# A change to a kernel

A Trainium2 kernel in raw Bass. Each change is traced through the code before it is run; then its result is given, and at the end why.

## The inputs

The reference program's inputs, by name, type and shape:

~~~text
x: float32 [4, 256, 128]
ctx_1024: float32 [4, 256, 128]
mask_BxSxS2_ik0: int32 [4, 256, 256]
L0_xattn_w_q: float32 [128, 128]
L0_xattn_w_k: float32 [128, 128]
L0_xattn_w_v: float32 [128, 128]
L0_xattn_w_o: float32 [128, 128]
L0_xattn_b_o: float32 [128]
L0_ffn_gate_w: float32 [32, 128]
L0_ffn_gate_bias: float32 [32]
L0_ffn_expert_gate: float32 [32, 64, 128]
L0_ffn_expert_up: float32 [32, 64, 128]
L0_ffn_expert_down: float32 [32, 128, 64]
L0_ffn_shared_gate: float32 [128, 128]
L0_ffn_shared_up: float32 [128, 128]
L0_ffn_shared_down: float32 [128, 128]
~~~

## The kernel

This version passes the check below. Parts that the changes do not touch are left out, as marked.

~~~python
from contextlib import ExitStack
import numpy as np
import concourse.bass as bass
from concourse import mybir
F32 = mybir.dt.float32
F32R = mybir.dt.float32r
BF16 = mybir.dt.bfloat16
I32 = mybir.dt.int32
ALU = mybir.AluOpType
ACT = mybir.ActivationFunctionType
AX = mybir.AxisListType
P = 128
B, S, D = 4, 256, 128
H, DK = 16, 8
T = B * S
NC = T // P
QC = S // P
PAIRS = H // 2
PARTS = 3
BLOCKS = 6
STACK = BLOCKS * DK
STACKM = STACK + PARTS
HALFP = P // 2
VW = 32
VSLOT = VW // 2
E, I = 32, 64
NG, GE = 4, 8
TOPK = 8
FF = E * I + 2 * I
NI = FF // P
HALF = T // 2
HC = HALF // P
MASKED = -float(2**30)
QSCALE = float(1.0 / np.sqrt(np.float32(DK)))
EPS = 1e-5
ROUTED_SCALING = 2.5
FILL = -3.0e38
TAKEN = 3.0e38
PART_RING = 4
WB_RING = 3
LAG = 3
PIECES = 4
AHEAD = 12
KSPANS = [(0, S), (S, S), (2 * S, 2 * S)]
QSPANS = [(b * S, S) for b in range(B)]
def build(nc, x, ctxT, wqT, wkT, wvT, woT, bo, maskq, maskT, gwT, gbias, wgT, wuT, wdT,
          ident, identb, ones, qk_dram, m_dram, w_dram, outT):
    with ExitStack() as ctx:
        def sb(name, shape, dt):
            return ctx.enter_context(nc.sbuf_tensor(name, shape, dt))
        def sb_twice(first, then):
            with ExitStack() as early:
                before = [early.enter_context(nc.sbuf_tensor(*t)) for t in first]
            return before, [sb(*t) for t in then]
        def psum(name, shape, dt=F32):
            return ctx.enter_context(nc.psum_tensor(name, shape, dt))
        def sem(name):
            return ctx.enter_context(nc.semaphore(name))
# ... lines 59 to 63 left out
        idb_sb = sb("idb_sb", [P, P], BF16)
        m_sb = sb("m_sb", [P, 2, B, QC, S], I32)
        mq_sb, mt_sb = m_sb[:, 0], m_sb[:, 1]
        biasq = sb("biasq", [P, B, QC, S], BF16)
# ... lines 68 to 77 left out
        xnT = sb("xnT", [P, T], F32)
        stack = sb("stack", [P, PAIRS, 2, T], BF16)
        vs = sb("vs", [P, NC, H, VW], F32)
        def vs_of(u):
            return vs[:, :, :, :].rearrange("p c (g u j) w -> p (c g) u j w", u=2, j=4)[:, :, u]
        sums = sb("sums", [P, 2, QC, S], F32)
        top = sb("top", [P, B, QC, H], F32)
        top_rest = sb("top_rest", [P, QC, H], F32)
        ntop = sb("ntop", [P, QC, PARTS, H], BF16)
        ntopT = sb("ntopT", [PARTS * H, 2, S], BF16)
        (prob,), (gate, gu, hid, hidh, hidl) = sb_twice(
            [("prob", [P, 4, 2, QC, S], F32)],
            [("gate", [P, 3, HALF], F32), ("gu", [P, 2, HALF], F32), ("hid", [P, 3, HALF], F32),
             ("hidh", [P, PART_RING, HALF], F32R), ("hidl", [P, PART_RING, HALF], F32R)])
        (ctxT_sb, qp, kp, rest_q, rest_k, wq_sb, wk_sb, wv_sb), (wdh, wdl, eneg, wfin) = sb_twice(
# ... lines 93 to 138 left out
        t_ps = psum("t_ps", [P, 2, 512])
        o_ps = psum("o_ps", [P, 512])
        m_ps = psum("m_ps", [P, 512])
        m_psb = m_ps[:, :].bitcast(BF16)
# ... lines 143 to 145 left out
        d_mq = [sem(f"loaded_maskq{b}") for b in range(B)]
        d_mt = [sem(f"loaded_maskT{b}") for b in range(B)]
        d_gw, d_gb, d_wg, d_wu, d_wd, d_ones = (sem(f"loaded_{n}") for n in ("gw", "gb", "wg", "wu", "wd", "ones"))
        q_out = [sem(f"q_parts_in_dram{b}") for b in range(B)]
        k_out = [sem(f"k_parts_in_dram{i}") for i in range(len(KSPANS))]
        stack_in = [sem(f"stacks_loaded{b}") for b in range(B)]
        m_out = [sem(f"maxima_in_dram{b}") for b in range(B)]
        m_in = [sem(f"maxima_loaded{b}") for b in range(B)]
        pool_set = sem("pool_set")
        bo_added = sem("bo_added")
        biasq_ready = sem("biasq_ready")
        biast_ready = sem("biast_ready")
        var_ready = sem("var_ready")
        rstd_ready = sem("rstd_ready")
# ... lines 160 to 162 left out
        k_ps, q_ps = sem("k_ps"), sem("q_ps")
        k_high, q_high = sem("k_high"), sem("q_high")
        k_rest, q_rest = sem("k_rest"), sem("q_rest")
        k_low, q_low = sem("k_low"), sem("q_low")
        v_ps = sem("v_ps")
        v_ready = sem("v_ready")
        dve_step = sem("dve_step")
        s_ready = sem("s_ready")
        top_ready = sem("top_ready")
        ntop_ready = sem("ntop_ready")
        ntopT_ready = sem("ntopT_ready")
# ... lines 174 to 177 left out
        m_written = sem("m_written")
        m_read = sem("m_read")
# ... lines 180 to 196 left out
        gu_ready = sem("gu_ready")
        hid_ready, hidh_ready, hidl_ready = sem("hid_ready"), sem("hidh_ready"), sem("hidl_ready")
        wd_split = sem("wd_split")
        down_done = sem("down_done")
        yT_ready = sem("yT_ready")
        stored = sem("stored")
        uses = [("xnT", 0), ("xnT", 1), ("ntop", 0), ("xnT", 2), ("xnT", 3)]
        for b in range(B):
            if b == B - 1:
                uses += [("eneg", 0)]
            if b >= 1:
                uses += [("o", b - 1, 1), ("on", b - 1), ("proj", b - 1)]
            if b + 1 < B:
                uses += [("ntop", b + 1)]
            uses += [("o", b, 0)]
            if b == B - 1:
                uses += [("wT", 0)]
            if b >= 1:
                uses += [("xn2T", b - 1), ("logit", b - 1)]
        uses += [("o", B - 1, 1), ("on", B - 1), ("proj", B - 1), ("xn2T", B - 1), ("logit", B - 1),
                 ("eneg", 1), ("wT", 1)]
        def use(*key):
            return uses.index(tuple(key))
        pair_col = [(b, p) for b in range(B) for p in range(PAIRS)]
        NP = len(pair_col)
        def chunk_of(k):
            f, i = divmod(k, NI)
            c = (i - f) % NI
            return f, c, (f * (NI - 1) + c if c < NI - 1 else None)
        LAST = NP - AHEAD
        def t_bank(n, j):
            place = (n - LAST) % 3 if n >= LAST else 2
            return t_ps[:, j, :] if place == 2 else s_ps[:, 2 * place + j, :]
        def gu_bank(r, k):
            return s_ps[:, 2 * r + k % 3, :] if k % 3 < 2 else t_ps[:, r, :]
        step_of = {chunk_of(k)[2]: k for k in range(2 * NI)}
        def span_of(b):
            return min(b, len(KSPANS) - 1)
        def k_place(i):
            return t_ps[:, 0, 0:KSPANS[i][1]]
        def q_place(b):
            return t_ps[:, 1, 0:S] if b < B - 1 else o_ps[:, 0:S]
        block = ctx.enter_context(nc.Block())
        @block.sync
        def _(sp):
            xv = x.rearrange("(c p) d -> p c d", p=P)
            sp.dma_start(x_sb[:, 0:QC, :], xv[:, 0:QC, :]).then_inc(d_x, 16)
            sp.dma_start(mq_sb[:, 0, :, :], maskq[0].rearrange("(c p) k -> p c k", p=P)).then_inc(d_mq[0], 16)
# ... lines 245 to 248 left out
            sp.dma_start(x_sb[:, QC:NC, :], xv[:, QC:NC, :]).then_inc(d_xrest, 16)
            def to_dram(which, parts, span, part, count, block, times, out):
                t0, n = span
                src = parts[:, part:part + count, t0:t0 + n]
                if times > 1:
                    src = src.broadcast_to([P, times, n])
                sp.dma_start(qk_dram[block:block + count * times, :, which, t0:t0 + n].rearrange("c r t -> r c t"),
                             src).then_inc(out, 16)
            def k_to_dram(i):
                sp.wait_ge(k_low, i + 1)
                for block, count in ((0, 3), (3, 2), (5, 1)):
                    to_dram(1, kp, KSPANS[i], 0, count, block, 1, k_out[i])
            def q_to_dram(i):
                sp.wait_ge(q_high, 2 * i + 1)
                to_dram(0, qp, QSPANS[i], 0, 1, 0, 3, q_out[i])
                sp.wait_ge(q_high, 2 * i + 2)
                to_dram(0, qp, QSPANS[i], 1, 1, 3, 2, q_out[i])
                sp.wait_ge(q_low, i + 1)
                to_dram(0, qp, QSPANS[i], 2, 1, 5, 1, q_out[i])
            def stacks_back(b):
                t0, n = QSPANS[b]
                sp.wait_ge(k_out[span_of(b)], 48)
                sp.wait_ge(q_out[b], 48)
                src = qk_dram.rearrange("c (d j p) w t -> j (c d) (p w) t", d=DK, j=2)
                for j in range(2):
                    sp.dma_start(stack[HALFP * j:HALFP * j + STACK, :, :, t0:t0 + n].rearrange("r p w t -> r (p w) t"),
                                 src[j, :, :, t0:t0 + n]).then_inc(stack_in[b], 16)
            sp.dma_start(wv_sb[:, :], wvT).then_inc(d_wv, 16)
            sp.dma_start(idb_sb[:, :], identb).then_inc(d_idb, 16)
            k_to_dram(0)
            sp.dma_start(ctxT_sb[:, S:T], ctxT[:, S:T]).then_inc(d_ctxrest, 16)
            sp.dma_start(mq_sb[:, 1, :, :], maskq[1].rearrange("(c p) k -> p c k", p=P)).then_inc(d_mq[1], 16)
            q_to_dram(0)
            stacks_back(0)
            k_to_dram(1)
            q_to_dram(1)
            stacks_back(1)
            for b in range(B):
                sp.wait_ge(ntopT_ready, b + 1)
                sp.dma_start(m_dram[b], ntopT[:, b % 2, :]).then_inc(m_out[b], 16)
                sp.wait_ge(m_out[b], 16)
                src = m_dram[b].rearrange("(c p j) t -> j c p t", c=PARTS, j=2)
                for j in range(2):
                    sp.dma_start(stack[HALFP * j + STACK:HALFP * j + STACKM, :, 0, b * S:(b + 1) * S],
                                 src[j]).then_inc(m_in[b], 16)
                if b == 0:
                    k_to_dram(2)
                    for late in range(2, B):
                        q_to_dram(late)
                        stacks_back(late)
            def store(f):
                sp.wait_ge(yT_ready, f + 1)
                sp.dma_start(outT[:, f * HALF:(f + 1) * HALF], yT[:, f * HALF:(f + 1) * HALF]).then_inc(stored, 16)
# ... lines 302 to 319 left out
        def _(pool):
            nc.gpsimd.memset(minus_half[:, :], -0.5).then_inc(pool_set, 1)
            pool.wait_ge(pool_set, 1)
            for n, (a, e) in enumerate(((0, QC), (QC, NC))):
                pool.wait_ge(var_ready, n + 1)
# ... lines 325 to 334 left out
            for b in range(2, B):
                pool.wait_ge(d_mq[b], 16)
                nc.gpsimd.tensor_scalar(biasq[:, b, :, :], mq_sb[:, b, :, :], 0.0, MASKED,
                                        ALU.is_equal, ALU.mult).then_inc(biasq_ready, 1)
            pool.dma_start(w_sb[:, :], wgT).then_inc(d_wg, 16)
            for b in range(B):
                pool.wait_ge(d_mt[b], 16)
                nc.gpsimd.tensor_scalar(biast[:, b, :, :], mt_sb[:, b, :, :], 0.0, MASKED,
                                        ALU.is_equal, ALU.mult).then_inc(biast_ready, 1)
            pool.dma_start(bo_sb[:, :], bo.partition_broadcast(P)).then_inc(d_bo, 16)
            pool.dma_start(wo_sb[:, :], woT).then_inc(d_wo, 16)
            pool.dma_start(gw_sb[:, :], gwT).then_inc(d_gw, 16)
            pool.dma_start(gb_sb[:, :], gbias.partition_broadcast(P)).then_inc(d_gb, 16)
            pool.wait_ge(d_bo, 16)
            pool.wait_ge(xn_ready, NC)
            for c in range(NC):
                last = nc.gpsimd.tensor_tensor(xb_sb[:, c, :], x_sb[:, c, :], bo_sb[:, :], ALU.add)
            last.then_inc(bo_added, 1)
            pool.wait_ge(d_gw, 16)
            nc.gpsimd.tensor_copy(gwh[:, :], gw_sb[:, :]).then_inc(gw_split, 1)
            pool.wait_ge(gw_split, 1)
            nc.gpsimd.tensor_tensor(gwl[:, :], gw_sb[:, :], gwh[:, :].bitcast(F32), ALU.subtract).then_inc(gw_split, 1)
            def rstd2_step(b):
                pool.wait_ge(var2_ready, b + 1)
                cs = slice(QC * b, QC * b + QC)
                nc.gpsimd.tensor_tensor(rstd2[:, cs], vareps2[:, cs], minus_half[:, cs], ALU.pow).then_inc(rstd2_ready, 1)
            for r, (hi, lo) in enumerate(((wgh, wgl), (wuh, wul))):
                pool.wait_ge(w_rounded, PIECES * (r + 1))
                nc.gpsimd.tensor_tensor(lo[:, :], w_sb[:, :], hi[:, :].bitcast(F32), ALU.subtract).then_inc(w_split, 1)
                if r == 0:
                    pool.wait_ge(m_in[1], 32)
                    pool.wait_ge(w_split, 1)
                    pool.dma_start(w_sb[:, :], wuT).then_inc(d_wu, 16)
                    pool.wait_ge(biasq_ready, B)
                    pool.wait_ge(biast_ready, B)
                    pool.dma_start(wd_sb[:, :, :], wdT.rearrange("(c p) d -> p c d", p=P)).then_inc(d_wd, 16)
                    rstd2_step(0)
            rstd2_step(1)
            pool.wait_ge(wd_split, PIECES)
            nc.gpsimd.tensor_tensor(wdl[:, :, :], wd_sb[:, :, :], wdh[:, :, :].bitcast(F32),
                                    ALU.subtract).then_inc(wd_split, 1)
            rstd2_step(2)
            for k in range(2 * NI):
                if k == 5:
                    rstd2_step(3)
                pool.wait_ge(hidh_ready, k + 1)
                nc.gpsimd.tensor_tensor(hidl[:, k % PART_RING, :], hid[:, k % 3, :],
                                        hidh[:, k % PART_RING, :].bitcast(F32), ALU.subtract).then_inc(hidl_ready, 1)
        @block.tensor
        def _(pe):
            def m_use(*key):
                n = use(*key)
                if n:
                    pe.wait_ge(m_read, n)
            def k_proj(i):
                t0, n = KSPANS[i]
                if i:
                    pe.wait_ge(d_ctxrest, 16)
                    pe.wait_ge(k_rest, i)
                nc.tensor.matmul(k_place(i), wk_sb[:, :], ctxT_sb[:, t0:t0 + n],
                                 start=True, stop=True).then_inc(k_ps, 1)
            def x_transposes(i):
                t0, n = QSPANS[i]
                m_use("xnT", i)
                pe.wait_ge(xn_ready, (t0 + n) // P)
                for c in range(n // P):
                    last = nc.tensor.transpose(m_ps[:, c * P:(c + 1) * P], xn[:, t0 // P + c, :], id_sb[:, :])
                last.then_inc(m_written, 1)
            def q_proj(i):
                t0, n = QSPANS[i]
                pe.wait_ge(xnT_ready, i + 1)
                if i == B - 1:
                    pe.wait_ge(v_ready, 4)
                elif i:
                    pe.wait_ge(q_rest, i)
                nc.tensor.matmul(q_place(i), wq_sb[:, :], xnT[:, t0:t0 + n],
                                 start=True, stop=True).then_inc(q_ps, 1)
            def keep_warm(count):
                pe.wait_ge(v_ready, 4)
                for _ in range(count):
                    nc.tensor.matmul(o_ps[:, :], idb_sb[:, :], biasq[:, 0, :, :], start=True, stop=True)
            def v_proj(i):
                pe.wait_ge(v_ready if i else d_wv, 2 * i if i else 16)
                for c in range(4):
                    last = nc.tensor.matmul(o_ps[:, c * P:(c + 1) * P],
                                            ctxT_sb[:, (4 * i + c) * P:(4 * i + c + 1) * P], wv_sb[:, :],
                                            start=True, stop=True)
                last.then_inc(v_ps, 1)
            def scores(n):
                b, p = pair_col[n]
                t0 = b * S
                r = 2 * (n % 2)
                if n >= 2:
                    pe.wait_ge(top_ready, n - 1)
                if p == 0:
                    pe.wait_ge(biasq_ready, b + 1)
                    pe.wait_ge(stack_in[b], 32)
                heads = 2 if n < AHEAD else 1
                for j in range(heads):
                    nc.tensor.matmul(s_ps[:, r + j, :], idb_sb[:, :], biasq[:, b, :, :],
                                     start=True, stop=False, skip_group_check=True)
                for c in range(QC):
                    for j in range(2):
                        rows = slice(HALFP * j, HALFP * j + STACK)
                        last = nc.tensor.matmul(s_ps[:, r + j, c * S:(c + 1) * S],
                                                stack[rows, p, 0, t0 + c * P:t0 + (c + 1) * P],
                                                stack[rows, p, 1, t0:t0 + S],
                                                start=(j >= heads and c == 0), stop=True, skip_group_check=True)
                last.then_inc(s_ready, 1)
            def scores_t(n):
                b, p = pair_col[n]
                t0 = b * S
                if n == 0:
                    pe.wait_ge(k_rest, len(KSPANS))
                    pe.wait_ge(q_rest, B - 1)
                    pe.wait_ge(d_ones, 32)
                if p == 0:
                    pe.wait_ge(biast_ready, b + 1)
                    pe.wait_ge(m_in[b], 32)
                def mask(j):
                    if n >= LAST + 2:
                        pe.wait_ge(p_ready, 2 * (n - 3) + j + 1)
                    elif n >= LAST:
                        pe.wait_ge(top_ready, n - LAST + NP - 1)
                    elif n >= 1:
                        pe.wait_ge(p_ready, 2 * (n - 1) + j + 1)
                    nc.tensor.matmul(t_bank(n, j), idb_sb[:, :], biast[:, b, :, :],
                                     start=True, stop=False, skip_group_check=True)
                def product(j, c):
                    rows = slice(HALFP * j, HALFP * j + STACKM)
                    return nc.tensor.matmul(t_bank(n, j)[:, c * S:(c + 1) * S],
                                            stack[rows, p, 1, t0 + c * P:t0 + (c + 1) * P],
                                            stack[rows, p, 0, t0:t0 + S],
                                            start=False, stop=True, skip_group_check=True)
                if n + AHEAD < NP:
                    mask(0)
                    mask(1)
                    product(0, 0)
                    product(1, 0)
                    product(0, 1).then_inc(t_ready, 1)
                    product(1, 1).then_inc(t_ready, 1)
                else:
                    for j in range(2):
                        mask(j)
                        product(j, 0)
                        product(j, 1).then_inc(t_ready, 1)
            def pv(q):
                b, g, u = q // 4, q // 2 % 2, q % 2
                pe.wait_ge(p_ready, 4 * q + 4)
                if q == 0:
                    pe.wait_ge(v_ready, 4)
                    pe.wait_ge(q_rest, B)
                    pe.wait_ge(pool_set, 2)
                if b >= 1 and u == 0:
                    pe.wait_ge(oT_ready, 2 * (b - 1) + g + 1)
                for c in range(QC):
                    for j in range(4):
                        n = 2 * q + j // 2
                        last = nc.tensor.matmul(o_ps[VW * j:VW * (j + 1), g * S:(g + 1) * S],
                                                vs[:, QC * b + c, 8 * g + 4 * u + j, :],
                                                prob[:, n % 4, j % 2, c, :],
                                                start=(u == 0 and c == 0), stop=(u == 1 and c == QC - 1),
                                                skip_group_check=True)
                last.then_inc(pv_done, 1)
            def ntop_transpose(b):
                m_use("ntop", b)
                pe.wait_ge(ntop_ready, b + 1)
                for c in range(QC):
                    last = nc.tensor.transpose(m_psb[0:PARTS * H, c * P:(c + 1) * P], ntop[:, c, :, :], idb_sb[:, :])
                last.then_inc(m_written, 1)
            def o_transpose(b, half):
                m_use("o", b, half)
                pe.wait_ge(oT_ready, 2 * b + half + 1)
                for c in range(QC):
                    last = nc.tensor.transpose(m_ps[:, c * P:(c + 1) * P], oT[:, half, c * P:(c + 1) * P], id_sb[:, :])
                last.then_inc(m_written, 1)
            def on_transpose(b):
                m_use("on", b)
                pe.wait_ge(o_ready, 2 * b + 2)
                for c in range(QC):
                    last = nc.tensor.transpose(m_ps[:, c * P:(c + 1) * P], o_sb[:, QC * b + c, :], id_sb[:, :])
                last.then_inc(m_written, 1)
            def out_proj(b):
                m_use("proj", b)
                pe.wait_ge(onT_ready, b + 1)
                if b == 0:
                    pe.wait_ge(d_wo, 16)
                for c in range(QC):
                    last = nc.tensor.matmul(m_ps[:, c * P:(c + 1) * P], onT[:, c * P:(c + 1) * P], wo_sb[:, :],
                                            start=True, stop=True)
                last.then_inc(m_written, 1)
            def xn2_transpose(b):
                m_use("xn2T", b)
# ... lines 528 to 548 left out
            def w_transpose(f):
                m_use("wT", f)
                pe.wait_ge(wfin_ready, f + 1)
                for c in range(HC):
                    last = nc.tensor.transpose(m_ps[0:E, c * P:(c + 1) * P], wfin[:, c, :], id_sb[:, :])
                last.then_inc(m_written, 1)
            def y_bank(f):
                return o_ps if f == 0 else m_ps
# ... lines 557 to 566 left out
            def gate_up(k):
# ... lines 568 to 576 left out
                for r, (hi, lo, ready, free) in enumerate(((wgh, wgl, g_ready, gate_ready),
# ... lines 578 to 582 left out
                    nc.tensor.matmul(out, hi[:, w], xl[:, t], start=False, stop=False)
                    nc.tensor.matmul(out, lo[:, w], xh[:, t], start=False, stop=True).then_inc(ready, 1)
            def down(k):
                f, c, _ = chunk_of(k)
# ... lines 587 to 593 left out
                nc.tensor.matmul(out, wdh[:, c, :], l, start=False, stop=(k % NI == NI - 1),
                                 skip_group_check=True).then_inc(down_done, 1)
            pe.wait_ge(d_wk, 16)
            pe.wait_ge(d_ctx, 16)
# ... lines 598 to 602 left out
            k_proj(1)
            v_proj(0)
            x_transposes(1)
            k_proj(2)
            q_proj(1)
            pe.wait_ge(d_idb, 16)
            for n in range(AHEAD - 1):
                scores(n)
                if n == PAIRS + 1:
                    ntop_transpose(0)
                    v_proj(1)
                    x_transposes(2)
                    q_proj(2)
            keep_warm(12)
            x_transposes(3)
            keep_warm(4)
            q_proj(3)
            late = {0: (AHEAD - 1,), 1: (AHEAD,), 2: (AHEAD + 1, AHEAD + 2)}
            for n in range(NP):
                b, p = pair_col[n]
                if n not in late and n + AHEAD < NP:
                    scores(n + AHEAD)
                scores_t(n)
                for m in late.get(n, ()):
                    scores(m)
                if n >= 2 and n % 2 == 0:
                    pv(n // 2 - 1)
                if (b, p) == (B - 1, 0):
                    eneg_transpose(0)
                if b >= 1 and p == 1:
                    o_transpose(b - 1, 1)
                if b >= 1 and p == 2:
                    on_transpose(b - 1)
                if b >= 1 and p == 3:
                    out_proj(b - 1)
                if p == 4 and b + 1 < B:
                    ntop_transpose(b + 1)
                if p == 5:
                    o_transpose(b, 0)
                if (b, p) == (B - 1, 6):
                    w_transpose(0)
                if b >= 1 and p == 6:
                    xn2_transpose(b - 1)
                if b >= 1 and p == 7:
                    logits(b - 1)
            gate_up(0)
# ... lines 649 to 663 left out
        def _(act):
            def high_part(i, ps, place, span, parts, high, scale):
                t0, n = span
                act.wait_ge(ps, i + 1)
                nc.scalar.activation(parts[:, 0, t0:t0 + n], place, ACT.Copy, scale=scale).then_inc(high, 1)
            def mid_part(i, span, parts, high, rest_ready, rest):
                t0, n = span
                act.wait_ge(rest_ready, i + 1)
                nc.scalar.activation(parts[:, 1, t0:t0 + n], rest[:, 0:n], ACT.Copy).then_inc(high, 1)
            def v_copy(i):
                act.wait_ge(v_ps, i + 1)
                for u in range(2):
                    src = o_ps[:, :].rearrange("p (c u j d) -> p c u j d", u=2, j=4, d=DK)[:, :, u]
                    nc.scalar.activation(vs_of(u)[:, 8 * i:8 * i + 8, :, u * VSLOT:u * VSLOT + DK], src,
                                         ACT.Copy).then_inc(v_ready, 1)
            def xnT_copy(i):
                t0, n = QSPANS[i]
                act.wait_ge(m_written, use("xnT", i) + 1)
                nc.scalar.activation(xnT[:, t0:t0 + n], m_ps[:, 0:n], ACT.Copy).then_inc(m_read, 1)
                act.wait_ge(m_read, use("xnT", i) + 1)
                act.sem_inc(xnT_ready, 1)
            def ntopT_copy(b):
                act.wait_ge(m_written, use("ntop", b) + 1)
                if b >= 2:
                    act.wait_ge(m_out[b - 2], 16)
                nc.scalar.activation(ntopT[:, b % 2, :], m_psb[0:PARTS * H, 0:S], ACT.Copy).then_inc(m_read, 1)
                act.wait_ge(m_read, use("ntop", b) + 1)
                act.sem_inc(ntopT_ready, 1)
            def exp(n):
                if n >= 4:
                    act.wait_ge(pv_done, (n - 4) // 2 + 1)
                for j in range(2):
                    act.wait_ge(t_ready, 2 * n + j + 1)
                    nc.scalar.activation(prob[:, n % 4, j, :, :].rearrange("p c q -> p (c q)"), t_bank(n, j),
                                         ACT.Exp).then_inc(p_ready, 1)
            def oT_copy(h):
                act.wait_ge(pv_done, 2 * h + 2)
                if h >= 2:
                    act.wait_ge(m_written, use("o", h // 2 - 1, h % 2) + 1)
                nc.scalar.activation(oT[:, h % 2, :], o_ps[:, h % 2 * S:(h % 2 + 1) * S], ACT.Copy).then_inc(oT_ready, 1)
            def onT_copy(b):
                act.wait_ge(m_written, use("on", b) + 1)
                nc.scalar.activation(onT[:, :], m_ps[:, 0:S], ACT.Copy).then_inc(m_read, 1)
                act.wait_ge(m_read, use("on", b) + 1)
                act.sem_inc(onT_ready, 1)
            def xh_copy(b):
                act.wait_ge(m_written, use("xn2T", b) + 1)
                nc.scalar.activation(xh[:, b * S:(b + 1) * S], m_ps[:, 0:S], ACT.Copy).then_inc(xh_ready, 1)
            def eneg_step(b):
                act.wait_ge(m_written, use("logit", b) + 1)
                nc.scalar.activation(eneg[0:E, b * S:(b + 1) * S], m_ps[0:E, 0:S], ACT.Exp, scale=-1.0).then_inc(m_read, 1)
                act.wait_ge(m_read, use("logit", b) + 1)
                act.sem_inc(eneg_ready, 1)
            def w_rows_copy(f):
                act.wait_ge(m_written, use("wT", f) + 1)
                nc.scalar.activation(w_rows[0:E, f * HALF:(f + 1) * HALF], m_ps[0:E, 0:HALF], ACT.Copy).then_inc(m_read, 1)
                act.wait_ge(m_read, use("wT", f) + 1)
                act.sem_inc(w_rows_ready, 1)
# ... lines 722 to 736 left out
            def wd_high(i):
                if i == 0:
                    for out in q_out + k_out:
                        act.wait_ge(out, 48)
                    act.wait_ge(v_ps, 2)
                    act.wait_ge(d_wd, 16)
                c = slice(i * FF // PIECES, (i + 1) * FF // PIECES)
                nc.scalar.activation(wdh[:, :, :].rearrange("p c d -> p (c d)")[:, c],
                                     wd_sb[:, :, :].rearrange("p c d -> p (c d)")[:, c], ACT.Copy).then_inc(wd_split, 1)
            def y_copy(f):
                act.wait_ge(down_done, (f + 1) * NI)
                bank = o_ps if f == 0 else m_ps
                nc.scalar.activation(yT[:, f * HALF:(f + 1) * HALF], bank[:, :], ACT.Copy).then_inc(yT_ready, 1)
            def k_high_part(i):
                high_part(i, k_ps, k_place(i), KSPANS[i], kp, k_high, 1.0)
            def k_mid_part(i):
                mid_part(i, KSPANS[i], kp, k_high, k_rest, rest_k)
            def q_high_part(i):
                high_part(i, q_ps, q_place(i), QSPANS[i], qp, q_high, QSCALE)
            def q_mid_part(i):
                mid_part(i, QSPANS[i], qp, q_high, q_rest, rest_q[:, i % 2, :])
            for i in range(2):
# ... lines 759 to 768 left out
            for b in range(B):
                act.dma_start(mt_sb[:, b, :, :], maskT[b].rearrange("(c p) k -> p c k", p=P)).then_inc(d_mt[b], 16)
            for j in range(2):
                act.dma_start(stack[HALFP * j + STACK:HALFP * j + STACKM, :, 1, :],
                              ones.rearrange("c (p t) -> c p t", p=PAIRS)).then_inc(d_ones, 16)
            ntopT_copy(0)
            v_copy(1)
            xnT_copy(2)
            k_mid_part(2)
            q_high_part(2)
            q_mid_part(2)
            xnT_copy(3)
            q_high_part(3)
            q_mid_part(3)
            for n in range(NP):
                b, p = pair_col[n]
                exp(n)
                if n >= 4 and n % 4 == 0:
                    oT_copy(n // 4 - 1)
                if 2 <= n < 2 + PIECES:
                    w_high(0, n - 2)
                if 12 <= n < 12 + PIECES:
                    w_high(1, n - 12)
                if 16 <= n < 16 + PIECES:
                    wd_high(n - 16)
                if b >= 1 and p == 2:
                    onT_copy(b - 1)
                if p == 4 and b + 1 < B:
                    ntopT_copy(b + 1)
                if (b, p) == (B - 1, 6):
                    w_rows_copy(0)
                if b >= 1 and p == 6:
                    xh_copy(b - 1)
                if b >= 1 and p == 7:
                    eneg_step(b - 1)
# ... lines 804 to 816 left out
        def _(dve):
            chain = [0]
            def link(ins):
                chain[0] += 1
                ins.then_inc(dve_step, 1)
                dve.wait_ge(dve_step, chain[0])
# ... lines 823 to 827 left out
            def keys_left(b):
                if b >= 2:
                    dve.wait_ge(biasq_ready, b + 1)
                cs = slice(QC * b, QC * b + QC)
                link(nc.vector.tensor_reduce(top_bias[:, cs], biasq[:, b, :, :], AX.X, ALU.max))
                link(nc.vector.tensor_scalar(any_key[:, cs], top_bias[:, cs], MASKED, None, ALU.is_gt))
# ... lines 834 to 841 left out
            def normalise(i):
                a, e = QSPANS[i][0] // P, sum(QSPANS[i]) // P
                dve.wait_ge(rstd_ready, min(i, 1) + 1)
                link(nc.vector.tensor_tensor(rs[:, a:e], rstd[:, a:e], any_key[:, a:e], ALU.mult))
                for c in range(a, e):
                    nc.vector.tensor_scalar(xn[:, c, :], x_sb[:, c, :], mean_var[:, c, 0:1], rs[:, c:c + 1],
                                            ALU.subtract, ALU.mult).then_inc(xn_ready, 1)
            def rest_step(i, place, span, parts, high, rest_ready, rest, scale):
                t0, n = span
                dve.wait_ge(high, 2 * i + 1)
                nc.vector.scalar_tensor_tensor(out=rest[:, 0:n], in0=place, scalar=scale,
                                               in1=parts[:, 0, t0:t0 + n], op0=ALU.mult,
                                               op1=ALU.subtract).then_inc(rest_ready, 1)
            def low_step(i, span, parts, high, rest_ready, rest, low):
                t0, n = span
                dve.wait_ge(high, 2 * i + 2)
                dve.wait_ge(rest_ready, i + 1)
                nc.vector.tensor_tensor(parts[:, 2, t0:t0 + n], rest[:, 0:n], parts[:, 1, t0:t0 + n],
                                        ALU.subtract).then_inc(low, 1)
            def row_max(n):
                b, p = pair_col[n]
                r = 2 * (n % 2)
                dve.wait_ge(s_ready, n + 1)
                if n >= AHEAD:
                    dve.wait_ge(top_ready, n - 1)
                    for c in range(QC):
                        nc.vector.tensor_tensor_reduce(
                            sums[:, n % 2, c, :], s_ps[:, r + 1, c * S:(c + 1) * S], biasq[:, b, c, :], 1.0, -3.0e38,
                            ALU.add, ALU.max, top[:, b, c, 2 * p + 1:2 * p + 2])
                    nc.vector.tensor_reduce(top[:, b, :, 2 * p],
                                            s_ps[:, r, :].rearrange("q (c k) -> q c k", c=QC),
                                            AX.X, ALU.max).then_inc(top_ready, 1)
                    return
                nc.vector.tensor_reduce(top[:, b, :, 2 * p:2 * p + 2].rearrange("q c j -> q j c"),
                                        s_ps[:, r:r + 2, :].rearrange("q j (c k) -> q j c k", c=QC),
                                        AX.X, ALU.max).then_inc(top_ready, 1)
            def minus_top(b):
                dve.wait_ge(top_ready, PAIRS * (b + 1))
                if b >= 1:
                    dve.wait_ge(m_written, use("ntop", b - 1) + 1)
                link(nc.vector.tensor_scalar(ntop[:, :, 0, :], top[:, b, :, :], -1.0, None, ALU.mult))
                link(nc.vector.scalar_tensor_tensor(out=top_rest[:, :, :], in0=top[:, b, :, :], scalar=-1.0,
                                                    in1=ntop[:, :, 0, :], op0=ALU.mult, op1=ALU.subtract))
                link(nc.vector.tensor_copy(ntop[:, :, 1, :], top_rest[:, :, :]))
                nc.vector.tensor_tensor(ntop[:, :, 2, :], top_rest[:, :, :], ntop[:, :, 1, :],
                                        ALU.subtract).then_inc(ntop_ready, 1)
            def divide(b, half):
                n = use("o", b, half)
                dve.wait_ge(m_written, n + 1)
                src = m_ps[:, 0:S].rearrange("q (c h w) -> q c h w", c=QC, w=VSLOT)
                link(nc.vector.reciprocal(zinv[:, :, :], src[:, :, :, DK]))
                dst = o_sb[:, QC * b:QC * b + QC, half * D // 2:(half + 1) * D // 2]
                link(nc.vector.tensor_tensor(dst.rearrange("q c (h d) -> q c h d", d=DK), src[:, :, :, 0:DK],
                                             zinv[:, :, :].unsqueeze(3).broadcast_to([P, QC, H // 2, DK]), ALU.mult))
                dve.sem_inc(m_read, 1)
                dve.sem_inc(o_ready, 1)
            def x1_add(b):
                dve.wait_ge(m_written, use("proj", b) + 1)
                if b == 0:
                    dve.wait_ge(bo_added, 1)
# ... lines 902 to 906 left out
            def x1_moments(b):
                moments(QC * b, QC * b + QC, x1, stats2, mean_var2, vareps2, var2_ready)
# ... lines 909 to 960 left out
                def chosen_scores():
                    link(nc.vector.scalar_tensor_tensor(out=wsel[:, cs, :], in0=eleft[:, cs, :], scalar=TAKEN,
                                                        in1=score[:, cs, :], op0=ALU.is_equal, op1=ALU.mult))
                    link(nc.vector.tensor_reduce(wsum[:, cs], wsel[:, cs, :], AX.X, ALU.add))
# ... lines 965 to 989 left out
            def k_rest_step(i):
                rest_step(i, k_place(i), KSPANS[i], kp, k_high, k_rest, rest_k, 1.0)
            def k_low_step(i):
                low_step(i, KSPANS[i], kp, k_high, k_rest, rest_k, k_low)
            def q_rest_step(i):
                rest_step(i, q_place(i), QSPANS[i], qp, q_high, q_rest, rest_q[:, i % 2, :], QSCALE)
            def q_low_step(i):
                low_step(i, QSPANS[i], qp, q_high, q_rest, rest_q[:, i % 2, :], q_low)
# ... lines 998 to 1011 left out
            k_rest_step(1)
            k_low_step(1)
            q_rest_step(1)
            q_low_step(1)
            for n in range(PAIRS):
                row_max(n)
            minus_top(0)
            keys_left(2)
            normalise(2)
            k_rest_step(2)
            row_max(PAIRS)
            q_rest_step(2)
            k_low_step(2)
            q_low_step(2)
            keys_left(3)
            normalise(3)
            row_max(PAIRS + 1)
            q_rest_step(3)
            row_max(PAIRS + 2)
            q_low_step(3)
            row_max(PAIRS + 3)
            first_routing = {0: (0, 1), 1: (2, 3), 2: (4,), 4: (5, 6)}
            for n in range(NP):
                b, p = pair_col[n]
                if n + AHEAD < NP:
                    row_max(n + AHEAD)
                    if (n + AHEAD) % PAIRS == PAIRS - 1:
                        minus_top((n + AHEAD) // PAIRS)
                if b >= 1 and p == 1:
                    divide(b - 1, 1)
                if b >= 1 and p == 3:
                    x1_add(b - 1)
                    x1_moments(b - 1)
                if b >= 1 and p == 5:
# ... lines 1046 to 1060 left out
_OUT = "outT"
def kernel(**inputs):
# ... lines 1063 to 1067 left out
    def in_turn(w):
        return w.reshape(2, 4, 2, DK, D).transpose(0, 2, 1, 3, 4).reshape(D, D)
    def by_feature(w):
        return in_turn(w).reshape(PAIRS, 2, DK, D).transpose(3, 2, 1, 0).reshape(D, D)
# ... lines 1072 to 1090 left out
    }
    arrays = {f"in_{k}": np.ascontiguousarray(v) for k, v in arrays.items()}
    nc = bacc.Bacc("TRN2", target_bir_lowering=False, num_devices=1)
    args = [nc.dram_tensor(k, v.shape, mybir.dt.from_np(v.dtype), kind="ExternalInput").ap()
            for k, v in arrays.items()]
    scratch = [nc.dram_tensor("qk_blocks", [BLOCKS, P, 2, T], BF16, kind="Internal").ap(),
               nc.dram_tensor("maxima", [B, PARTS * H, S], BF16, kind="Internal").ap(),
               nc.dram_tensor("routing", [2, E, HALF], F32, kind="Internal").ap()]
    out = nc.dram_tensor(_OUT, [D, T], F32, kind="ExternalOutput").ap()
    build(nc, *args, *scratch, out)
    r = run_bass_kernel_spmd(nc, [arrays], core_ids=[0])
    return r.results[0][_OUT].T.reshape(B, S, D)
~~~

## The check

Each version is built for the chip and then run in the instruction-level simulator with its race detector on. The run must end, and the outputs must be finite and agree with the reference within bounds. A version can fail by a data race, a semaphore race, a deadlock, NaN or inf, wrong values, a read of memory that it has not written, or a refusal by the build. The simulator fills memory that was never written with NaN and refuses most reads of bytes that still belong to an earlier tile. The race detector takes semaphore waits and drains, with what follows from them, as order. Queue order serves between TensorE's matmuls and transposes, except in the row-tile case below; on another engine it does not order a compute instruction's write after an earlier compute instruction's read, whatever the distance. It also counts as data races, when nothing orders them, two engines on one PSUM bank and 32-partition quadrant, reads included; two matmuls from different row tiles of one tiling mode into one bank and quadrant; and two Pool instructions in which different Q7 cores both read or both write the same 16 partitions, the cores being counted from each operand's start partition. A wait on an engine's compute instruction covers its earlier compute instructions. Most reads of SBUF or PSUM bytes last written under another tensor's name are refused, padding included.

## Change 1, to the kernel above

~~~diff
--- before.py
+++ after.py
@@ -41,6 +41,7 @@
 LAG = 3
 PIECES = 4
 AHEAD = 12
+MAXIMA = [(0, 0, H // 2), (0, H // 2, H // 2)] + [(b, 0, H) for b in range(1, B)]
 KSPANS = [(0, S), (S, S), (2 * S, 2 * S)]
 QSPANS = [(b * S, S) for b in range(B)]
 def build(nc, x, ctxT, wqT, wkT, wvT, woT, bo, maskq, maskT, gwT, gbias, wgT, wuT, wdT,
@@ -83,7 +84,7 @@
         sums = sb("sums", [P, 2, QC, S], F32)
         top = sb("top", [P, B, QC, H], F32)
         top_rest = sb("top_rest", [P, QC, H], F32)
-        ntop = sb("ntop", [P, QC, PARTS, H], BF16)
+        ntop = sb("ntop", [P, QC, PARTS * H], BF16)
         ntopT = sb("ntopT", [PARTS * H, 2, S], BF16)
         (prob,), (gate, gu, hid, hidh, hidl) = sb_twice(
             [("prob", [P, 4, 2, QC, S], F32)],
@@ -149,8 +150,8 @@
         q_out = [sem(f"q_parts_in_dram{b}") for b in range(B)]
         k_out = [sem(f"k_parts_in_dram{i}") for i in range(len(KSPANS))]
         stack_in = [sem(f"stacks_loaded{b}") for b in range(B)]
-        m_out = [sem(f"maxima_in_dram{b}") for b in range(B)]
-        m_in = [sem(f"maxima_loaded{b}") for b in range(B)]
+        m_out = [sem(f"maxima_in_dram{g}") for g in range(len(MAXIMA))]
+        m_in = [sem(f"maxima_loaded{g}") for g in range(len(MAXIMA))]
         pool_set = sem("pool_set")
         bo_added = sem("bo_added")
         biasq_ready = sem("biasq_ready")
@@ -200,15 +201,17 @@
         down_done = sem("down_done")
         yT_ready = sem("yT_ready")
         stored = sem("stored")
-        uses = [("xnT", 0), ("xnT", 1), ("ntop", 0), ("xnT", 2), ("xnT", 3)]
+        uses = [("xnT", 0), ("xnT", 1), ("ntop", 0), ("ntop", 1), ("xnT", 2), ("xnT", 3)]
         for b in range(B):
             if b == B - 1:
                 uses += [("eneg", 0)]
             if b >= 1:
                 uses += [("o", b - 1, 1), ("on", b - 1), ("proj", b - 1)]
-            if b + 1 < B:
-                uses += [("ntop", b + 1)]
+            if 1 <= b < B - 1:
+                uses += [("ntop", b + 2)]
             uses += [("o", b, 0)]
+            if b == 0:
+                uses += [("ntop", 2)]
             if b == B - 1:
                 uses += [("wT", 0)]
             if b >= 1:
@@ -235,7 +238,7 @@
         def k_place(i):
             return t_ps[:, 0, 0:KSPANS[i][1]]
         def q_place(b):
-            return t_ps[:, 1, 0:S] if b < B - 1 else o_ps[:, 0:S]
+            return t_ps[:, 1, 0:S] if b < 2 else o_ps[:, 0:S]
         block = ctx.enter_context(nc.Block())
         @block.sync
         def _(sp):
@@ -283,15 +286,16 @@
             k_to_dram(1)
             q_to_dram(1)
             stacks_back(1)
-            for b in range(B):
-                sp.wait_ge(ntopT_ready, b + 1)
-                sp.dma_start(m_dram[b], ntopT[:, b % 2, :]).then_inc(m_out[b], 16)
-                sp.wait_ge(m_out[b], 16)
-                src = m_dram[b].rearrange("(c p j) t -> j c p t", c=PARTS, j=2)
+            for g, (b, h0, heads) in enumerate(MAXIMA):
+                sp.wait_ge(ntopT_ready, g + 1)
+                sp.dma_start(m_dram[g, 0:PARTS * heads, :], ntopT[0:PARTS * heads, g % 2, :]).then_inc(m_out[g], 16)
+                sp.wait_ge(m_out[g], 16)
+                src = m_dram[g, 0:PARTS * heads, :].rearrange("(c p j) t -> j c p t", c=PARTS, j=2)
+                pairs = slice(h0 // 2, (h0 + heads) // 2)
                 for j in range(2):
-                    sp.dma_start(stack[HALFP * j + STACK:HALFP * j + STACKM, :, 0, b * S:(b + 1) * S],
-                                 src[j]).then_inc(m_in[b], 16)
-                if b == 0:
+                    sp.dma_start(stack[HALFP * j + STACK:HALFP * j + STACKM, pairs, 0, b * S:(b + 1) * S],
+                                 src[j]).then_inc(m_in[g], 16)
+                if g == 1:
                     k_to_dram(2)
                     for late in range(2, B):
                         q_to_dram(late)
@@ -362,7 +366,7 @@
                 pool.wait_ge(w_rounded, PIECES * (r + 1))
                 nc.gpsimd.tensor_tensor(lo[:, :], w_sb[:, :], hi[:, :].bitcast(F32), ALU.subtract).then_inc(w_split, 1)
                 if r == 0:
-                    pool.wait_ge(m_in[1], 32)
+                    pool.wait_ge(m_in[2], 32)
                     pool.wait_ge(w_split, 1)
                     pool.dma_start(w_sb[:, :], wuT).then_inc(d_wu, 16)
                     pool.wait_ge(biasq_ready, B)
@@ -403,7 +407,7 @@
             def q_proj(i):
                 t0, n = QSPANS[i]
                 pe.wait_ge(xnT_ready, i + 1)
-                if i == B - 1:
+                if i == 2:
                     pe.wait_ge(v_ready, 4)
                 elif i:
                     pe.wait_ge(q_rest, i)
@@ -446,11 +450,13 @@
                 t0 = b * S
                 if n == 0:
                     pe.wait_ge(k_rest, len(KSPANS))
-                    pe.wait_ge(q_rest, B - 1)
+                    pe.wait_ge(q_rest, 2)
                     pe.wait_ge(d_ones, 32)
                 if p == 0:
                     pe.wait_ge(biast_ready, b + 1)
-                    pe.wait_ge(m_in[b], 32)
+                for g, (its_batch, h0, _) in enumerate(MAXIMA):
+                    if (b, 2 * p) == (its_batch, h0):
+                        pe.wait_ge(m_in[g], 32)
                 def mask(j):
                     if n >= LAST + 2:
                         pe.wait_ge(p_ready, 2 * (n - 3) + j + 1)
@@ -496,11 +502,13 @@
                                                 start=(u == 0 and c == 0), stop=(u == 1 and c == QC - 1),
                                                 skip_group_check=True)
                 last.then_inc(pv_done, 1)
-            def ntop_transpose(b):
-                m_use("ntop", b)
-                pe.wait_ge(ntop_ready, b + 1)
+            def ntop_transpose(g):
+                heads = MAXIMA[g][2]
+                m_use("ntop", g)
+                pe.wait_ge(ntop_ready, g + 1)
                 for c in range(QC):
-                    last = nc.tensor.transpose(m_psb[0:PARTS * H, c * P:(c + 1) * P], ntop[:, c, :, :], idb_sb[:, :])
+                    last = nc.tensor.transpose(m_psb[0:PARTS * heads, c * P:(c + 1) * P],
+                                               ntop[:, c, 0:PARTS * heads], idb_sb[:, :])
                 last.then_inc(m_written, 1)
             def o_transpose(b, half):
                 m_use("o", b, half)
@@ -606,18 +614,18 @@
             k_proj(2)
             q_proj(1)
             pe.wait_ge(d_idb, 16)
-            for n in range(AHEAD - 1):
+            for n in range(PAIRS + 2):
                 scores(n)
-                if n == PAIRS + 1:
+                if n == PAIRS // 2 + 1:
                     ntop_transpose(0)
+                if n == PAIRS // 2 + 2:
                     v_proj(1)
-                    x_transposes(2)
-                    q_proj(2)
-            keep_warm(12)
-            x_transposes(3)
+            ntop_transpose(1)
             keep_warm(4)
-            q_proj(3)
-            late = {0: (AHEAD - 1,), 1: (AHEAD,), 2: (AHEAD + 1, AHEAD + 2)}
+            x_transposes(2)
+            q_proj(2)
+            keep_warm(4)
+            late = {0: (10,), 1: (11,), 2: (12,), 3: (13,), 4: (14,), 5: (15, 16), 6: (17, 18), 7: (19,)}
             for n in range(NP):
                 b, p = pair_col[n]
                 if n not in late and n + AHEAD < NP:
@@ -625,6 +633,9 @@
                 scores_t(n)
                 for m in late.get(n, ()):
                     scores(m)
+                if n == 0:
+                    x_transposes(3)
+                    q_proj(3)
                 if n >= 2 and n % 2 == 0:
                     pv(n // 2 - 1)
                 if (b, p) == (B - 1, 0):
@@ -635,10 +646,12 @@
                     on_transpose(b - 1)
                 if b >= 1 and p == 3:
                     out_proj(b - 1)
-                if p == 4 and b + 1 < B:
-                    ntop_transpose(b + 1)
+                if p == 4 and 1 <= b < B - 1:
+                    ntop_transpose(b + 2)
                 if p == 5:
                     o_transpose(b, 0)
+                if (b, p) == (0, 6):
+                    ntop_transpose(2)
                 if (b, p) == (B - 1, 6):
                     w_transpose(0)
                 if b >= 1 and p == 6:
@@ -682,12 +695,13 @@
                 nc.scalar.activation(xnT[:, t0:t0 + n], m_ps[:, 0:n], ACT.Copy).then_inc(m_read, 1)
                 act.wait_ge(m_read, use("xnT", i) + 1)
                 act.sem_inc(xnT_ready, 1)
-            def ntopT_copy(b):
-                act.wait_ge(m_written, use("ntop", b) + 1)
-                if b >= 2:
-                    act.wait_ge(m_out[b - 2], 16)
-                nc.scalar.activation(ntopT[:, b % 2, :], m_psb[0:PARTS * H, 0:S], ACT.Copy).then_inc(m_read, 1)
-                act.wait_ge(m_read, use("ntop", b) + 1)
+            def ntopT_copy(g):
+                rows = PARTS * MAXIMA[g][2]
+                act.wait_ge(m_written, use("ntop", g) + 1)
+                if g >= 2:
+                    act.wait_ge(m_out[g - 2], 16)
+                nc.scalar.activation(ntopT[0:rows, g % 2, :], m_psb[0:rows, 0:S], ACT.Copy).then_inc(m_read, 1)
+                act.wait_ge(m_read, use("ntop", g) + 1)
                 act.sem_inc(ntopT_ready, 1)
             def exp(n):
                 if n >= 4:
@@ -772,17 +786,19 @@
                 act.dma_start(stack[HALFP * j + STACK:HALFP * j + STACKM, :, 1, :],
                               ones.rearrange("c (p t) -> c p t", p=PAIRS)).then_inc(d_ones, 16)
             ntopT_copy(0)
+            k_mid_part(2)
             v_copy(1)
+            ntopT_copy(1)
             xnT_copy(2)
-            k_mid_part(2)
             q_high_part(2)
             q_mid_part(2)
-            xnT_copy(3)
-            q_high_part(3)
-            q_mid_part(3)
             for n in range(NP):
                 b, p = pair_col[n]
                 exp(n)
+                if n == 0:
+                    xnT_copy(3)
+                    q_high_part(3)
+                    q_mid_part(3)
                 if n >= 4 and n % 4 == 0:
                     oT_copy(n // 4 - 1)
                 if 2 <= n < 2 + PIECES:
@@ -793,8 +809,10 @@
                     wd_high(n - 16)
                 if b >= 1 and p == 2:
                     onT_copy(b - 1)
-                if p == 4 and b + 1 < B:
-                    ntopT_copy(b + 1)
+                if p == 4 and 1 <= b < B - 1:
+                    ntopT_copy(b + 2)
+                if (b, p) == (0, 6):
+                    ntopT_copy(2)
                 if (b, p) == (B - 1, 6):
                     w_rows_copy(0)
                 if b >= 1 and p == 6:
@@ -875,15 +893,18 @@
                 nc.vector.tensor_reduce(top[:, b, :, 2 * p:2 * p + 2].rearrange("q c j -> q j c"),
                                         s_ps[:, r:r + 2, :].rearrange("q j (c k) -> q j c k", c=QC),
                                         AX.X, ALU.max).then_inc(top_ready, 1)
-            def minus_top(b):
-                dve.wait_ge(top_ready, PAIRS * (b + 1))
-                if b >= 1:
-                    dve.wait_ge(m_written, use("ntop", b - 1) + 1)
-                link(nc.vector.tensor_scalar(ntop[:, :, 0, :], top[:, b, :, :], -1.0, None, ALU.mult))
-                link(nc.vector.scalar_tensor_tensor(out=top_rest[:, :, :], in0=top[:, b, :, :], scalar=-1.0,
-                                                    in1=ntop[:, :, 0, :], op0=ALU.mult, op1=ALU.subtract))
-                link(nc.vector.tensor_copy(ntop[:, :, 1, :], top_rest[:, :, :]))
-                nc.vector.tensor_tensor(ntop[:, :, 2, :], top_rest[:, :, :], ntop[:, :, 1, :],
+            def minus_top(g):
+                b, h0, heads = MAXIMA[g]
+                h = slice(h0, h0 + heads)
+                dve.wait_ge(top_ready, PAIRS * b + (h0 + heads) // 2)
+                if g >= 1:
+                    dve.wait_ge(m_written, use("ntop", g - 1) + 1)
+                parts = ntop[:, :, 0:PARTS * heads].rearrange("q c (a h) -> q c a h", a=PARTS)
+                link(nc.vector.tensor_scalar(parts[:, :, 0, :], top[:, b, :, h], -1.0, None, ALU.mult))
+                link(nc.vector.scalar_tensor_tensor(out=top_rest[:, :, h], in0=top[:, b, :, h], scalar=-1.0,
+                                                    in1=parts[:, :, 0, :], op0=ALU.mult, op1=ALU.subtract))
+                link(nc.vector.tensor_copy(parts[:, :, 1, :], top_rest[:, :, h]))
+                nc.vector.tensor_tensor(parts[:, :, 2, :], top_rest[:, :, h], parts[:, :, 1, :],
                                         ALU.subtract).then_inc(ntop_ready, 1)
             def divide(b, half):
                 n = use("o", b, half)
@@ -1015,13 +1036,15 @@
             q_low_step(1)
             for n in range(PAIRS):
                 row_max(n)
-            minus_top(0)
+                if n == PAIRS // 2 - 1:
+                    minus_top(0)
+                    k_rest_step(2)
+            minus_top(1)
             keys_left(2)
             normalise(2)
-            k_rest_step(2)
             row_max(PAIRS)
+            k_low_step(2)
             q_rest_step(2)
-            k_low_step(2)
             q_low_step(2)
             keys_left(3)
             normalise(3)
@@ -1036,7 +1059,7 @@
                 if n + AHEAD < NP:
                     row_max(n + AHEAD)
                     if (n + AHEAD) % PAIRS == PAIRS - 1:
-                        minus_top((n + AHEAD) // PAIRS)
+                        minus_top((n + AHEAD) // PAIRS + 1)
                 if b >= 1 and p == 1:
                     divide(b - 1, 1)
                 if b >= 1 and p == 3:
@@ -1094,7 +1117,7 @@
     args = [nc.dram_tensor(k, v.shape, mybir.dt.from_np(v.dtype), kind="ExternalInput").ap()
             for k, v in arrays.items()]
     scratch = [nc.dram_tensor("qk_blocks", [BLOCKS, P, 2, T], BF16, kind="Internal").ap(),
-               nc.dram_tensor("maxima", [B, PARTS * H, S], BF16, kind="Internal").ap(),
+               nc.dram_tensor("maxima", [len(MAXIMA), PARTS * H, S], BF16, kind="Internal").ap(),
                nc.dram_tensor("routing", [2, E, HALF], F32, kind="Internal").ap()]
     out = nc.dram_tensor(_OUT, [D, T], F32, kind="ExternalOutput").ap()
     build(nc, *args, *scratch, out)
~~~

### Trace

1. The hunks, in order.
- `MAXIMA` = [(0,0,8),(0,8,8),(1,0,16),(2,0,16),(3,0,16)], five groups; batch 0 is split in two.
- `ntop` becomes [P, QC, 48]; `m_out`, `m_in` and `m_dram` are indexed by group.
- `uses`: ("ntop",1) now precedes ("xnT",2); ("ntop",2) follows ("o",0,0); ("ntop",b+2) comes at b=1,2.
- `q_place`: batches 2 and 3 now sit in `o_ps[:, 0:S]`; formerly only batch 3 did.
- SP loop: five groups, a `pairs` slice, and late q/k stores after g==1. Pool waits `m_in[2]`.
- PE: the `v_ready` wait moves to `q_proj(2)`; `scores_t` waits q_rest 2 and a per-group `m_in`; `ntop_transpose` is by group; the prologue, `keep_warm` calls, `late` and x_transposes(3)/q_proj(3) are rearranged.
- ACT and DVE: `ntopT_copy`, `minus_top`, `k_mid_part(2)`, `k_rest_step(2)` and the batch 3 steps move.

2. Are the group shapes sound? For g=0, `ntop[:, c, 0:24]` holds 3 parts of 8 heads; `minus_top` views `0:24` as a=3, h=8 and writes all three parts. The transpose fills `m_psb[0:24]`, ACT copies rows 0:24, and SP stores rows 0:24 and views them as c=3, p=4, j=2. Its destination has 3 rows, pairs 0:4 and 256 columns, which agrees with `src[j]`. For g=1 the pairs are 4:8. For g=2..4 there are 48 rows and 8 pairs. Every row that is read was written for that group.

3. Are the buffers reused safely? `minus_top(1)` waits `m_written >= use("ntop",0)+1 = 3`, the increment of the last transpose of group 0, before it overwrites `ntop`. `ntopT_copy(2)` writes slot 0 after `m_out[0] >= 16`; `ntopT_copy(1)` uses slot 1. The group rows of `m_dram` are distinct. The waits close this.

4. Does the `m_ps` numbering fit issue order? The early uses are xnT0=0, xnT1=1, ntop0=2, ntop1=3, xnT2=4, xnT3=5. PE issues ntop_transpose(0) after scores(5), ntop_transpose(1) after scores(9), then x_transposes(2), and x_transposes(3) inside n=0. ACT copies in the same order. For batch 0, o(0,0) is at p=5 and ntop 2 at n=6, as listed. The counts match.

5. Do the prologue waits all get met? scores(5) needs top_ready 4, given by row_max(3). minus_top(0) then raises ntop_ready to 1. `k_rest_step(2)` waits `k_high >= 5`; the line that issues k_high_part(2) is left out, though the old order also needed it before `k_mid_part(2)`. `k_mid_part(2)` waits k_rest 3, given by that DVE step. v_proj(1) comes after scores(6); ACT reaches v_copy(1) and raises v_ready to 4. scores(8) and scores(9) need top_ready 7 and 8, given by row_max(6) and row_max(7). minus_top(1) then frees ntop_transpose(1). normalise(2) gives xn_ready 6 for x_transposes(2). PE therefore reaches q_proj(2) without a cycle in the printed lines.

6. Is `o_ps` safe for `q_proj(2)`? Before it, v_proj(1) filled `o_ps`, and ACT read it in v_copy(1). `if i == 2: pe.wait_ge(v_ready, 4)` covers both of its reads. The earlier `keep_warm(4)` has the same wait, and nobody reads its output. So the product lands properly in `o_ps[:, 0:S]`, and `q_ps` becomes 3.

7. What follows that product on PE? The new lines are `q_proj(2)` and then `keep_warm(4)`. The body of keep_warm is `pe.wait_ge(v_ready, 4)` followed by `nc.tensor.matmul(o_ps[:, :], idb_sb[:, :], biasq[:, 0, :, :], start=True, stop=True)`, four times. v_ready is already 4, so the wait passes at once. These matmuls write all 512 columns of `o_ps`, columns 0:256 among them, where the batch 2 query product lies.

8. Do the readers of that product finish first? ACT's `q_high_part(2)` waits `q_ps >= 3` and reads `q_place(2)` = `o_ps[:, 0:S]`; DVE's `q_rest_step(2)` waits `q_high >= 5` and reads it again. PE waits on neither q_high nor q_rest between q_proj(2) and keep_warm. The first later PE wait on q_rest for batch 2 is `q_proj(3)`'s `pe.wait_ge(q_rest, i)` with i=3, after scores_t(0). Hence nothing orders the four writes against the ACT read or the DVE read. In the old order both keep_warm calls preceded `q_proj(3)`, then the only product in `o_ps`; the move of batch 2 into `o_ps` brought a keep_warm behind a live product.

9. What would the machine do? The matmuls follow immediately with `start=True`, and the Trainium skill's PSUM page says that such a first matmul overwrites the data, and that a TensorE write beside a ScalarE or VectorE read of one bank and quadrant is a collision. ACT could thus read mask bias in place of q. Wrong values could follow, but the unordered access comes before them.

10. The remaining places. `q_proj(3)` waits q_rest 3, so the batch 2 reads are complete; pv(0) waits q_rest 4 before reusing `o_ps`. `scores_t(0)` reuses `t_ps`: k_rest 3 clears bank 0, and q_rest 2 clears bank 1, which q now leaves after batch 1. scores(10) needs top_ready 9, from row_max(8), and scores(11) needs 10, from row_max(9); both precede q_rest_step(3) on DVE. ntop_transpose(2) at n=6 needs divide(0,0) complete; the line that calls divide for half 0 is left out, so its place against row_max(19) stays open. That point comes later than step 7 in any case.

11. Weighing. The group bookkeeping appears consistent. The fault of steps 7 and 8 rests on printed lines alone and holds on every schedule: no semaphore connects the batch 2 readers to the second `keep_warm(4)`. The open point at n=6 is only possible and comes later. The forecast is a data race on the `o_ps` bank between the second `keep_warm(4)` and `q_high_part(2)` or `q_rest_step(2)`.

Verdict before the run: it fails with a data race (chance of passing: 3 in 100).

### Result

The version failed with a data race.

~~~text
PsumBankConflict: PSUM bank conflict (core 0): Activation READ(o_ps) and the earlier PE WRITE(o_ps) both use PSUM bank 6, partitions 0-31, and nothing orders them: the earlier instruction is PE instruction #92 and engine Activation is only synchronized with PE instructions through #88.
Prior Instruction I-481 :  PE Matmult out=[dt.float32@o_ps_set:[[512, 128], [1, 512]]] in=[dt.bfloat16@biasq_set:[[2048, 128], [1, 512]], dt.bfloat16@idb_sb_set:[[128, 128], [1, 128]]] start_tensor_calc=True stop_tensor_calc=True tile_size=(128, 128) tile_position=(0, 0) 
Current Instruction I-1698 : ACT Activation wait:S[q_ps]>=3 out=[dt.bfloat16@qp_set+512:[[3072, 128], [1, 256]]] in=[dt.float32@o_ps_set:[[512, 128], [1, 256]], 0, 0.3535533845424652, 0] func=ActivationFunctionType.Copy  update:S[q_high]++1
~~~

## Trying a fix

Steps 7 and 8 found this fault: `q_ps` >= 3 synchronizes Activation with PE only through #88, evidently `q_proj(2)`; #92 is then the fourth `keep_warm(4)` matmul into `o_ps`, bank 6. Putting those fillers before `q_proj(2)` removes every unordered write.

~~~diff
--- before.py
+++ after.py
@@ -624,6 +624,6 @@
             keep_warm(4)
             x_transposes(2)
+            keep_warm(4)
             q_proj(2)
-            keep_warm(4)
             late = {0: (10,), 1: (11,), 2: (12,), 3: (13,), 4: (14,), 5: (15, 16), 6: (17, 18), 7: (19,)}
             for n in range(NP):
~~~

The fillers now precede `q_proj(2)` in PE queue order, after both `v_copy(1)` reads. `q_proj(3)` waits for `q_rest` 3, and `pv(0)` for 4, so each later `o_ps` write follows the readers. No count or wait changes. The remaining risk is `ntop_transpose(2)` at n=6: a left-out `divide(0, 0)` placed after `row_max(19)` would deadlock. It likely comes earlier, so the patch should pass. Chance of passing: 85 in 100.

The patched version passed the check.

The run confirms that no race or deadlock remains in the check; the patched version was not run on a chip. The patch cures the fault: queue order puts the fillers ahead of the product and no wait is added. It gives up filler work between `q_proj(2)` and `scores_t(0)`, and `q_proj(2)` now queues behind four more matmuls. The forecast's "It likely comes earlier", of `divide(0, 0)`, was a guess at left-out lines.

## Why change 1 failed

The rule that decides the case is the check's: two engines on one PSUM bank and 32-partition quadrant need an order, reads included. In the kernel before the change both `keep_warm` calls stood before `q_proj(3)`, then the only query product in `o_ps`, so PE queue order protected it.

A chip would be harmed: the PSUM page says such an overlap raises `PSUM_COLLISION` and spoils reads, and where the filler matmuls land before a read, without overlap in time, the mask bias replaces the query product. This was not run.

The trace in hindsight. Step 8 decided it. Step 6 had cleared only the write into `o_ps`, and step 7 turned to what follows it. Step 9's mask bias read in place of q was not seen, since the conflict stopped the run first.

Step 10's "pv(0) waits q_rest 4 before reusing `o_ps`" holds, and the same step names the q_rest 3 wait that covers the earlier reuse by `q_proj(3)`.

Step 5 rested on the left-out call of k_high_part(2). Step 10's doubt about `divide(0, 0)` against row_max(19) rested on left-out lines; the patched version's pass settles it for the check.

To carry over. When a live result moves into a PSUM bank that filler matmuls also write, list every filler call issued after the producing matmul and check that it is ordered, by its own wait or an earlier one on its engine, after the result's last reader on each engine.
